# A change to a kernel

A Trainium2 kernel in Tile. Each change is traced through the code before it is run; then its result is given, and at the end why.

## The inputs

From the reference program:

~~~python
kernel_name = 'mk_adj_preln_d2_adj_512_5e125e'
~~~

The reference program's inputs, by name, type and shape:

~~~text
x: float32 [128, 128, 512]
adj: float32 [128, 128, 128]
L0_gnn_W1: float32 [1024, 512]
L0_gnn_b1: float32 [1024]
L0_gnn_gamma: float32 [1024]
L0_gnn_beta: float32 [1024]
L0_gnn_W2: float32 [512, 1024]
L0_gnn_b2: float32 [512]
L1_gnn_W: float32 [512, 1024]
~~~

## The kernel

This version passes the check below.

~~~python
from contextlib import ExitStack
import concourse.bass as bass
import concourse.tile as tile
from concourse import mybir
from concourse._compat import with_exitstack
FP = mybir.dt.float32
FR = mybir.dt.float32r
AF = mybir.ActivationFunctionType
ALU = mybir.AluOpType
AX = mybir.AxisListType
PSUM = bass.MemoryType.PSUM
DRAM = bass.MemoryType.DRAM
EPS_LN = 1e-5
EPS_DEG = 1e-6
TINY = 1.1754943508222875e-38
DOWN = 1.0 - 2.0**-13
ONE_UP = 1.0 + 2.0**-12
@with_exitstack
def gnn_kernel(
    ctx: ExitStack,
    tc: tile.TileContext,
    x: bass.AP,
    adj: bass.AP,
    w1t: bass.AP,
    b1: bass.AP,
    gamma: bass.AP,
    beta: bass.AP,
    w2t: bass.AP,
    b2: bass.AP,
    wt: bass.AP,
    out: bass.AP,
):
    nc = tc.nc
    N, C, D = x.shape
    DH = w1t.shape[1]
    P = 128
    B = 32
    Q = P // B
    KD, KH = D // P, DH // P
    assert C == P and D == 512 and DH == 2 * D
    ADD, SUB, MUL, MAX, AND = ALU.add, ALU.subtract, ALU.mult, ALU.max, ALU.bitwise_and
    copy = nc.scalar.activation
    const = ctx.enter_context(tc.tile_pool(name="const", bufs=1))
    pool = ctx.enter_context(tc.tile_pool(name="pool", bufs=1))
    dram = ctx.enter_context(tc.tile_pool(name="dram", bufs=3, space=DRAM))
    psum = ctx.enter_context(tc.tile_pool(name="psum", bufs=6, space=PSUM))
    def bank(name):
        return psum.tile([P, 512], FP, tag="w", name=name)
    def small_bank(name):
        return psum.tile([P, 512], FP, tag="n", name=name, bufs=2)
    b1_bc = const.tile([P, DH], FP, name="b1_bc")
    b2_bc = const.tile([P, D], FP, name="b2_bc")
    c0 = const.tile([P, D], FP, name="c0")
    gb = const.tile([P, 2, KH], FP, name="gb")
    eps = const.tile([P, 1], FP, name="eps")
    nc.vector.memset(eps, EPS_LN)
    def parts(tag, k, n):
        return {m: const.tile([P, k, n], FP, name=tag + m) for m in "hld"}
    w1, w2, w3 = parts("w1", KD, DH), parts("w2", KH, D), parts("w3", KD, DH)
    RAW = {}
    def raw(key, tag, chunks):
        RAW[key] = t = pool.tile([P, chunks, 512], FP, tag=tag, name="raw")
        return t
    def split_weight(w, key, ks, cols, eng):
        h, l, d = (w[m][:, ks, cols].bitcast(FR) for m in "hld")
        a = RAW.pop(key)
        copy(h, a, AF.Copy, scale=DOWN)
        eng.tensor_tensor(l, a, h, SUB)
        copy(l, l, AF.Copy, scale=4096.0)
        eng.tensor_tensor(d, l, h, SUB)
    HALVES = slice(0, 512), slice(512, 1024)
    PAIRS = tuple(slice(k, k + 2) for k in range(0, KH, 2))
    def load_w1():
        src = w1t.rearrange("(k p) h -> p k h", p=P)
        for half in range(2):
            for i in range(2):
                t = raw((1, half, i), ("r", "t1", "t2", "t3")[2 * half + i], 2)
                nc.scalar.dma_start(out=t, in_=src[:, PAIRS[i], HALVES[half]])
    def split_w1():
        for half in range(2):
            for i in range(2):
                split_weight(w1, (1, half, i), PAIRS[i], HALVES[half],
                             (nc.vector, nc.gpsimd)[half * i])
    W2_TILES = ((0, 2, "t1"), (2, 2, "t2"), (4, 2, "t3"), (6, 1, "h1"), (7, 1, "h2"))
    def load_w2():
        src = w2t.rearrange("(j k a) o -> j a k o", j=Q, a=B)
        for k, n, tag in W2_TILES:
            t = raw((2, k), tag, n)
            for j in range(Q):
                nc.sync.dma_start(out=t[B * j : B * (j + 1)], in_=src[j, :, k : k + n])
    def scale_w2():
        for k, n, _ in W2_TILES:
            for i in range(n):
                t = RAW[2, k][:, i, :]
                copy(t, t, AF.Copy, scale=vector_of(1, k + i))
    def split_w2():
        for k, n, _ in W2_TILES:
            split_weight(w2, (2, k), slice(k, k + n), slice(0, D), nc.vector)
    ROUNDS = tuple(tuple((c // KD, c % KD) for c in range(3 * i, min(3 * i + 3, 2 * KD)))
                   for i in range(3))
    def load_w3(i):
        src = wt.rearrange("(n j k a) o -> n j a k o", n=2, j=Q, a=B)
        for (half, k), tag in zip(ROUNDS[i], ("h1", "h2", "h3")):
            t = raw((3, half, k), tag, 1)
            for j in range(Q):
                nc.sync.dma_start(out=t[B * j : B * (j + 1), 0], in_=src[1 - half, j, :, k])
    def split_w3(i):
        for half, k in ROUNDS[i]:
            split_weight(w3, (3, half, k), slice(k, k + 1), HALVES[half], nc.gpsimd)
    def load_small():
        for dst, src in ((b1_bc, b1), (b2_bc, b2)):
            nc.sync.dma_start(out=dst, in_=src.partition_broadcast(P))
        for j in range(Q):
            for i, v in enumerate((beta, gamma)):
                nc.sync.dma_start(
                    out=gb[B * j : B * (j + 1), i].rearrange("a (l m) -> a l m", m=2),
                    in_=v.rearrange("(l a) (j m) -> j a l m", a=B, j=Q)[j])
    def vector_of(i, k):
        c = 2 * (k % 4) + k // 4
        return gb[:, i, c : c + 1]
    def chunk_of_w2(k):
        return RAW[2, k][:, 0, :] if k > 5 else RAW[2, k - k % 2][:, k % 2, :]
    def beta_row():
        pc = small_bank("pc")
        for k in range(KH):
            nc.tensor.matmul(pc, vector_of(0, k).to_broadcast([P, P]), chunk_of_w2(k),
                             start=(k == 0), stop=(k == KH - 1))
        nc.vector.tensor_copy(c0, pc)
    X, ADJ, ADJB, ANT = {}, {}, {}, {}
    def load_blocks(dst, src):
        for j in range(Q):
            nc.sync.dma_start(
                out=dst[B * j : B * (j + 1)].rearrange("b (i a) -> b i a", a=B),
                in_=src.rearrange("(i b) (j a) -> j b i a", b=B, a=B)[j],
            )
    def load_x(g):
        X[g] = pool.tile([P, D], FP, tag="x", name="x_t", bufs=6)
        nc.sync.dma_start(out=X[g], in_=x[g])
    def load_adj(g):
        ADJ[g] = pool.tile([P, P], FP, tag="adj", name="adj_t")
        nc.sync.dma_start(out=ADJ[g], in_=adj[g])
    def load_adjb(g):
        ADJB[g] = pool.tile([P, P], FP, tag="adjb", name="adjb", bufs=2)
        load_blocks(ADJB[g], adj[g])
    NM, SD, RS = {}, {}, {}
    def centre(key, sums, width):
        NM[key] = nm = pool.tile([P, 1], FP, tag=f"nm{key[0]}", name="nm", bufs=2)
        copy(nm, sums, AF.Copy, scale=-1.0 / width)
    def spread(key, src, junk, width):
        ss = pool.tile([P, 1], FP, tag=f"ss{key[0]}", name="ss", bufs=2)
        copy(junk, src, AF.Square, bias=NM[key], accum_out=ss)
        SD[key] = sd = pool.tile([P, 1], FP, tag=f"sd{key[0]}", name="sd", bufs=2)
        copy(sd, ss, AF.Sqrt, bias=eps, scale=1.0 / width)
    def sums(key, src, junk, width, func=AF.Identity):
        sm = pool.tile([P, 1], FP, tag=f"sm{key[0]}", name="sm", bufs=2)
        copy(junk, src, func, accum_out=sm)
        centre(key, sm, width)
    def scales(g, kind):
        key = kind, g
        RS[key] = rs = pool.tile([P, 2], FP, tag=f"rs{kind}", name="rs", bufs=2)
        nc.vector.reciprocal(rs[:, 0:1], SD.pop(key))
        nc.vector.tensor_tensor(rs[:, 1:2], NM.pop(key), rs[:, 0:1], MUL)
    def normalise(key, dst, src, func):
        rs = RS.pop(key)
        copy(dst, src, func, bias=rs[:, 1:2], scale=rs[:, 0:1])
    SB, HT, S, DN, H0, Z, PZ = ({} for _ in range(7))
    def mean_operator(g):
        a = ADJ.pop(g)
        deg = pool.tile([P, 1], FP, tag="deg", name="deg", bufs=2)
        nc.vector.tensor_reduce(deg, a, AX.X, ADD)
        nc.vector.tensor_scalar(deg, deg, EPS_DEG, None, MAX)
        nc.vector.reciprocal(deg, deg)
        nc.vector.tensor_scalar(a, a, deg, None, MUL)
        ADJ[g] = a
    def mean_out(g):
        ANT[g] = trip_out(ADJ.pop(g), "an")
    def mean_in(g):
        d = ANT[g]
        ANT[g] = pool.tile([P, P], FP, tag="anb", name="anb")
        load_blocks(ANT[g], d)
    def mean_transpose(g):
        anb = ANT[g]
        ANT[g] = pool.tile([P, P], FP, tag="ant", name="ant", bufs=4)
        nc.vector.transpose(ANT[g], anb)
    def incidence(g):
        HT[g] = at = pool.tile([P, P], FP, tag="ht", name="adjt")
        nc.vector.transpose(at, ADJB.pop(g))
        SB[g] = sb = pool.tile([P, P + 1], FP, tag="sb", name="sb")
        nc.vector.tensor_copy(sb[:, P : P + 1], at[:, 0:1])
        nc.vector.tensor_scalar(at, at, 0.0, None, ALU.not_equal)
        cnt = pool.tile([P, 1], FP, tag="cnt", name="cnt", bufs=2)
        nc.vector.tensor_reduce(cnt, at, AX.X, ADD)
        nc.vector.tensor_scalar(cnt, cnt, 1.0, None, MAX)
        nc.vector.reciprocal(cnt, cnt)
        nc.vector.tensor_scalar(sb[:, :P], at, cnt, None, MUL)
    def node_matrix(g):
        ps = small_bank("ps_s")
        nc.tensor.matmul(ps[:, : P + 1], HT.pop(g), SB.pop(g), start=True, stop=True)
        S[g] = pool.tile([P, P], FP, tag="s", name="s", bufs=4)
        copy(S[g], ps[:, :P], AF.Copy)
        inv = pool.tile([P, 1], FP, tag="inv", name="inv", bufs=2)
        w = ps[:, P : P + 1]
        nc.vector.tensor_scalar(inv, w, TINY, None, MAX)
        nc.vector.reciprocal(inv, inv)
        DN[g] = dn = pool.tile([P, 2], FP, tag="dinv", name="dinv", bufs=6)
        nc.vector.scalar_tensor_tensor(dn[:, 0:1], w, 0.0, inv, ALU.is_gt, MUL)
        nc.vector.tensor_scalar(dn[:, 1:2], dn[:, 0:1], ONE_UP, None, MUL)
    def x_sums(g):
        H0[g] = pool.tile([P, D], FP, tag="B", name="h0")
        sums((1, g), X[g], H0[g], D)
        spread((1, g), X[g], H0[g], D)
    def x_norm(g):
        normalise((1, g), H0[g], X[g], AF.Relu)
    def residual(g):
        nc.gpsimd.tensor_tensor(X[g], X[g], H0[g], ADD)
        nc.gpsimd.tensor_tensor(X[g], X[g], b2_bc, ADD)
    def conv1_nodes(g):
        PZ[g] = z = small_bank("pz")
        for k in range(KD):
            nc.tensor.matmul(z[:, k * P : (k + 1) * P], H0[g][:, k * P : (k + 1) * P], S[g],
                             start=True, stop=True)
    def conv1_high(g):
        Z[g] = z = pool.tile([P, 3, KD, P], FP, tag="z", name="z")
        h, l, d = (z[:, i].rearrange("p k c -> p (k c)").bitcast(FR) for i in range(3))
        pz = PZ.pop(g)
        copy(h, pz, AF.Copy, scale=DOWN)
        def low():
            nc.vector.tensor_tensor(l, pz, h, SUB)
        def rest():
            nc.vector.scalar_tensor_tensor(d, h, 2.0**-12, l, MUL, SUB)
        PZ[g] = low, rest
    def conv1_low(g):
        PZ[g][0]()
    def conv1_rest(g):
        PZ.pop(g)[1]()
        z = Z[g].bitcast(FR)
        Z[g] = [lambda k, i=i: z[:, i, k, :] for i in range(3)]
    def product(left, w, kk, cols, main=None, name="p"):
        wr = [w[m].bitcast(FR) for m in "hld"]
        pm, pd = bank(name + "m"), bank(name + "d")
        for i in range(2):
            for k in range(kk):
                nc.tensor.matmul(pm, left[i](k), wr[i][:, k, cols], start=(i == 0 and k == 0),
                                 stop=(i == 1 and k == kk - 1))
        main(pm)
        for k in range(kk):
            nc.tensor.matmul(pd, left[2](k), wr[2][:, k, cols], start=(k == 0),
                             stop=(k == kk - 1), skip_group_check=True)
        return pd
    R, PR, NT, N_LEFT, G, PG, PY, H3, H3T, H_LEFT, GB, PB, OP = ({} for _ in range(13))
    def conv1_weights(g, half):
        if half == 0:
            R[g] = pool.tile([P, DH], FP, tag="r", name="r")
        cols = HALVES[half]
        r, dn = R[g][:, cols], DN[g]
        PR[g, half] = product(Z[g], w1, KD, cols,
                              lambda pm: copy(r, pm, AF.Copy, scale=dn[:, 1:2]), "r")
    def conv1_out(g, half):
        cols = HALVES[half]
        r, dn = R[g][:, cols], DN[g]
        nc.vector.scalar_tensor_tensor(r, PR.pop((g, half)), dn[:, 0:1], r, MUL, ADD)
        nc.gpsimd.tensor_tensor(r, r, b1_bc[:, cols], ADD)
    def inner_sums(g):
        sums((2, g), R[g], R[g], DH, AF.Relu)
        spread((2, g), R[g], pool.tile([P, DH], mybir.dt.bfloat16, tag="hbt", name="junk"), DH)
    def inner_norm(g):
        normalise((2, g), R[g], R[g], AF.Identity)
    def trip_out(src, name):
        d = dram.tile(list(src.shape), FP, tag=name + "d", name=name + "_scratch")
        nc.sync.dma_start(out=d, in_=src)
        return d
    def trip_in(d, tag, name):
        width = d.shape[1]
        t = pool.tile([P, Q, width // P, B], FP, tag=tag, name=name + "b")
        for j in range(Q):
            nc.sync.dma_start(out=t[B * j : B * (j + 1)].rearrange("b i k a -> b i (k a)"),
                              in_=d.rearrange("(i b) (j e) -> j b i e", b=B, j=Q)[j])
        return t
    def turned(t, tag, name):
        nt = pool.tile([P, t.shape[2], P], FP, tag=tag, name=name + "t")
        nc.vector.transpose(nt.rearrange("p k (i b) -> p k i b", b=B),
                            t.rearrange("p i k a -> p k i a"))
        return nt
    def inner_out(g):
        NT[g] = trip_out(R.pop(g), "n")
    def inner_in(g):
        NT[g] = trip_in(NT[g], "t2", "n")
    SPLIT = {}
    def split_high(key, a, tags):
        h, l, d = ([list(a.shape), FP, tag, key[0] + m] for tag, m in zip(tags, "hld"))
        def part(shape, dtype, tag, name):
            return pool.tile(shape, dtype, tag=tag, name=name).bitcast(FR)
        h = part(*h)
        copy(h, a, AF.Copy, scale=DOWN)
        def low():
            SPLIT[key] = part(*l)
            nc.gpsimd.tensor_tensor(SPLIT[key], a, h, SUB)
        def rest():
            low = SPLIT.pop(key)
            t = part(*d)
            nc.vector.scalar_tensor_tensor(t, h, 2.0**-12, low, MUL, SUB)
            return [lambda k, v=v: v[:, k, :] for v in (h, low, t)]
        return low, rest
    def inner_turn(g):
        NT[g] = turned(NT[g], "t1", "n")
    def inner_high(g):
        NT[g] = split_high(("n", g), NT[g], ("t3", "t2", "t1"))
    def inner_low(g):
        NT[g][0]()
    def inner_rest(g):
        N_LEFT[g] = NT.pop(g)[1]()
    def conv2_weights(g):
        G[g] = t = pool.tile([P, D], FP, tag="A", name="g")
        PG[g] = product(N_LEFT.pop(g), w2, KH, slice(0, D),
                        lambda pm: copy(t, pm, AF.Copy, scale=ONE_UP), "g")
    def conv2_weights_out(g):
        nc.vector.tensor_tensor(G[g], PG.pop(g), G[g], ADD)
    def conv2_bias(g):
        nc.gpsimd.tensor_tensor(G[g], G[g], c0, ADD)
    def conv2_nodes(g):
        PY[g] = py = small_bank("py")
        nc.tensor.matmul(py, S.pop(g), G.pop(g), start=True, stop=True)
    def conv2_out(g):
        nc.vector.scalar_tensor_tensor(X[g], PY.pop(g), DN.pop(g)[:, 0:1], X[g], MUL, ADD)
    def layer1_sums(g):
        H3[g] = pool.tile([P, D], FP, tag="A", name="h3")
        sums((3, g), X[g], H3[g], D)
        spread((3, g), X[g], H3[g], D)
    def layer1_norm(g):
        normalise((3, g), H3[g], X[g], AF.Relu)
    def layer1_trip_out(g):
        H3T[g] = trip_out(H3.pop(g), "h")
    def layer1_trip_in(g):
        H3T[g] = trip_in(H3T[g], "hbt", "h")
    def layer1_turn(g):
        H3T[g] = turned(H3T[g], "h1", "h")
    def layer1_high(g):
        H3T[g] = split_high(("h", g), H3T[g], ("h2", "h3", "h1"))
    def layer1_low(g):
        H3T[g][0]()
    def layer1_rest(g):
        H_LEFT[g] = H3T.pop(g)[1]()
    def layer1_mean(g):
        GB[g] = t = pool.tile([P, D], FP, tag="B", name="gb_t")
        PB[g] = product(H_LEFT[g], w3, KD, slice(0, 512),
                        lambda pm: copy(t, pm, AF.Copy, scale=ONE_UP), "b")
    def layer1_mean_out(g):
        nc.vector.tensor_tensor(GB[g], PB.pop(g), GB[g], ADD)
    def layer1_self(g):
        o = pool.tile([P, D], FP, tag="A", name="o")
        OP[g] = o, product(H_LEFT.pop(g), w3, KD, slice(512, 1024),
                           lambda pm: copy(o, pm, AF.Copy, scale=ONE_UP), "a")
    def aggregate(g):
        nc.tensor.matmul(OP[g][1], ANT.pop(g), GB.pop(g), start=False, stop=True,
                         skip_group_check=True)
    def finish(g):
        o, pd = OP.pop(g)
        nc.vector.tensor_tensor(o, pd, o, ADD)
        nc.vector.scalar_tensor_tensor(X[g], o, 0.0, X[g], MAX, ADD)
        nc.sync.dma_start(out=out[g], in_=X.pop(g))
    def step(s):
        def do(f, g, *a):
            if 0 <= g < N:
                f(g, *a)
        do(load_x, s + 2)
        do(load_adjb, s + 3)
        do(load_adj, s)
        do(conv2_bias, s - 2)
        do(residual, s + 1)
        do(layer1_rest, s - 3)
        do(conv1_weights, s, 0)
        do(inner_turn, s - 1)
        do(conv1_out, s, 0)
        do(inner_high, s - 1)
        do(inner_low, s - 1)
        do(conv2_nodes, s - 2)
        do(conv2_out, s - 2)
        do(mean_operator, s)
        do(mean_out, s)
        do(conv1_weights, s, 1)
        do(conv1_out, s, 1)
        do(conv1_nodes, s + 1)
        do(layer1_sums, s - 2)
        do(scales, s - 2, 3)
        do(conv1_high, s + 1)
        do(layer1_norm, s - 2)
        do(layer1_trip_out, s - 2)
        do(mean_in, s)
        do(inner_rest, s - 1)
        do(conv1_low, s + 1)
        do(layer1_mean, s - 3)
        do(layer1_mean_out, s - 3)
        do(conv1_rest, s + 1)
        do(inner_sums, s)
        do(layer1_self, s - 3)
        do(scales, s, 2)
        do(inner_norm, s)
        do(layer1_trip_in, s - 2)
        do(inner_out, s)
        do(aggregate, s - 3)
        do(finish, s - 3)
        do(x_sums, s + 2)
        do(incidence, s + 2)
        do(scales, s + 2, 1)
        do(x_norm, s + 2)
        do(conv2_weights, s - 1)
        do(layer1_turn, s - 2)
        do(layer1_high, s - 2)
        do(layer1_low, s - 2)
        do(mean_transpose, s)
        do(inner_in, s)
        do(conv2_weights_out, s - 1)
        do(node_matrix, s + 2)
    with tc.manual_schedule():
        load_w1()
        load_x(0)
        load_adjb(0)
        load_x(1)
        load_adjb(1)
        load_small()
        for g in range(2):
            incidence(g)
            node_matrix(g)
        x_sums(0)
        scales(0, 1)
        x_norm(0)
        conv1_nodes(0)
        conv1_high(0)
        conv1_low(0)
        conv1_rest(0)
        residual(0)
        x_sums(1)
        scales(1, 1)
        x_norm(1)
        split_w1()
        load_adjb(2)
        load_w2()
        step(0)
        beta_row()
        scale_w2()
        split_w2()
        load_w3(0)
        split_w3(0)
        step(1)
        load_w3(1)
        split_w3(1)
        load_w3(2)
        split_w3(2)
        for s in range(2, N + 3):
            step(s)
_OUT = ((128, 128, 512), "float32")
def kernel(x, adj, L0_gnn_W1, L0_gnn_b1, L0_gnn_gamma, L0_gnn_beta, L0_gnn_W2, L0_gnn_b2, L1_gnn_W):
    import numpy as np
    import concourse.bacc as bacc
    from concourse.bass_utils import run_bass_kernel_spmd
    given = {
        "x": np.asarray(x),
        "adj": np.asarray(adj),
        "w1t": np.asarray(L0_gnn_W1).T,
        "b1": np.asarray(L0_gnn_b1),
        "gamma": np.asarray(L0_gnn_gamma).reshape(-1, 128).T,
        "beta": np.asarray(L0_gnn_beta).reshape(-1, 128).T,
        "w2t": np.asarray(L0_gnn_W2).T,
        "b2": np.asarray(L0_gnn_b2),
        "wt": np.asarray(L1_gnn_W).T,
    }
    nc = bacc.Bacc("TRN2", target_bir_lowering=False, num_devices=1)
    arrays, args = {}, []
    for name, a in given.items():
        a = np.ascontiguousarray(a)
        arrays[f"in_{name}_dram"] = a
        args.append(nc.dram_tensor(f"in_{name}_dram", a.shape, mybir.dt.from_np(a.dtype), kind="ExternalInput").ap())
    shape, dtype = _OUT
    args.append(nc.dram_tensor("out_dram", shape, mybir.dt.from_np(np.dtype(dtype)), kind="ExternalOutput").ap())
    with tile.TileContext(nc) as tc:
        gnn_kernel(tc, *args)
    r = run_bass_kernel_spmd(nc, [arrays], core_ids=[0])
    return r.results[0]["out_dram"]
~~~

## The check

Each version is built for the chip and then run in the instruction-level simulator with its race detector on. The run must end, and the outputs must be finite and agree with the reference within bounds. A version can fail by a data race, a semaphore race, a deadlock, NaN or inf, wrong values, a read of memory that it has not written, or a refusal by the build. The simulator fills memory that was never written with NaN and refuses most reads of bytes that still belong to an earlier tile. Tile gives a tile its slot at its first write; tiles of one tag take their slots in the order in which the code first writes them, while other ready work may be reordered; a deadlock over slots is found when the kernel is built.

## Change 1, to the kernel above

~~~diff
--- before.py
+++ after.py
@@ -40,6 +40,7 @@
     assert C == P and D == 512 and DH == 2 * D
     ADD, SUB, MUL, MAX, AND = ALU.add, ALU.subtract, ALU.mult, ALU.max, ALU.bitwise_and
     copy = nc.scalar.activation
+    HALVES = slice(0, 512), slice(512, 1024)
     const = ctx.enter_context(tc.tile_pool(name="const", bufs=1))
     pool = ctx.enter_context(tc.tile_pool(name="pool", bufs=1))
     dram = ctx.enter_context(tc.tile_pool(name="dram", bufs=3, space=DRAM))
@@ -54,82 +55,76 @@
     gb = const.tile([P, 2, KH], FP, name="gb")
     eps = const.tile([P, 1], FP, name="eps")
     nc.vector.memset(eps, EPS_LN)
-    def parts(tag, k, n):
-        return {m: const.tile([P, k, n], FP, name=tag + m) for m in "hld"}
-    w1, w2, w3 = parts("w1", KD, DH), parts("w2", KH, D), parts("w3", KD, DH)
+    def parts(tag):
+        return {m: const.tile([P, KH, 512], FP, name=tag + m) for m in "hld"}
+    w1, w2, w3 = parts("w1"), parts("w2"), parts("w3")
     RAW = {}
-    def raw(key, tag, chunks):
-        RAW[key] = t = pool.tile([P, chunks, 512], FP, tag=tag, name="raw")
-        return t
-    def split_weight(w, key, ks, cols, eng):
-        h, l, d = (w[m][:, ks, cols].bitcast(FR) for m in "hld")
-        a = RAW.pop(key)
-        copy(h, a, AF.Copy, scale=DOWN)
-        eng.tensor_tensor(l, a, h, SUB)
-        copy(l, l, AF.Copy, scale=4096.0)
-        eng.tensor_tensor(d, l, h, SUB)
-    HALVES = slice(0, 512), slice(512, 1024)
-    PAIRS = tuple(slice(k, k + 2) for k in range(0, KH, 2))
-    def load_w1():
+    class Chunks:
+        def __init__(self, w, k, n, tag):
+            self.raw = pool.tile([P, n, 512], FP, tag=tag, name="raw")
+            self.h, self.l, self.d = (w[m][:, k : k + n].bitcast(FR) for m in "hld")
+        def high(self):
+            copy(self.h, self.raw, AF.Copy, scale=DOWN)
+        def low(self, eng):
+            eng.tensor_tensor(self.l, self.raw, self.h, SUB)
+        def scale(self, eng=nc.scalar):
+            if eng is nc.scalar:
+                copy(self.l, self.l, AF.Copy, scale=4096.0)
+            else:
+                eng.tensor_scalar(self.l, self.l, 4096.0, None, MUL)
+        def rest(self, eng):
+            eng.tensor_tensor(self.d, self.l, self.h, SUB)
+        def split(self, eng):
+            self.high()
+            self.low(eng)
+            self.scale(nc.vector)
+            self.rest(eng)
+    def load_w1(half, i, queue):
         src = w1t.rearrange("(k p) h -> p k h", p=P)
-        for half in range(2):
-            for i in range(2):
-                t = raw((1, half, i), ("r", "t1", "t2", "t3")[2 * half + i], 2)
-                nc.scalar.dma_start(out=t, in_=src[:, PAIRS[i], HALVES[half]])
-    def split_w1():
-        for half in range(2):
-            for i in range(2):
-                split_weight(w1, (1, half, i), PAIRS[i], HALVES[half],
-                             (nc.vector, nc.gpsimd)[half * i])
-    W2_TILES = ((0, 2, "t1"), (2, 2, "t2"), (4, 2, "t3"), (6, 1, "h1"), (7, 1, "h2"))
-    def load_w2():
-        src = w2t.rearrange("(j k a) o -> j a k o", j=Q, a=B)
-        for k, n, tag in W2_TILES:
-            t = raw((2, k), tag, n)
-            for j in range(Q):
-                nc.sync.dma_start(out=t[B * j : B * (j + 1)], in_=src[j, :, k : k + n])
-    def scale_w2():
-        for k, n, _ in W2_TILES:
-            for i in range(n):
-                t = RAW[2, k][:, i, :]
-                copy(t, t, AF.Copy, scale=vector_of(1, k + i))
-    def split_w2():
-        for k, n, _ in W2_TILES:
-            split_weight(w2, (2, k), slice(k, k + n), slice(0, D), nc.vector)
-    ROUNDS = tuple(tuple((c // KD, c % KD) for c in range(3 * i, min(3 * i + 3, 2 * KD)))
-                   for i in range(3))
-    def load_w3(i):
+        c = RAW[1, half, i] = Chunks(w1, KD * half + 2 * i, 2, ("r", "t1", "t2", "t3")[2 * half + i])
+        queue.dma_start(out=c.raw, in_=src[:, 2 * i : 2 * i + 2, HALVES[half]])
+    W2_TILES = {6: (1, "h1"), 7: (1, "h2"), 0: (1, "h3"), 1: (1, "A"), 2: (2, "t1"), 4: (2, "t2")}
+    def load_w2(k):
+        n, tag = W2_TILES[k]
+        c = RAW[2, k] = Chunks(w2, k, n, tag)
+        for j in range(Q):
+            nc.sync.dma_start(
+                out=c.raw[B * j : B * (j + 1)],
+                in_=w2t.rearrange("(j k a) o -> j a k o", j=Q, a=B)[j, :, k : k + n])
+    def scale_w2(k):
+        for i in range(W2_TILES[k][0]):
+            t = RAW[2, k].raw[:, i, :]
+            nc.vector.tensor_scalar(t, t, vector_of(1, k + i), None, MUL)
+    def load_w3(c, tag):
         src = wt.rearrange("(n j k a) o -> n j a k o", n=2, j=Q, a=B)
-        for (half, k), tag in zip(ROUNDS[i], ("h1", "h2", "h3")):
-            t = raw((3, half, k), tag, 1)
-            for j in range(Q):
-                nc.sync.dma_start(out=t[B * j : B * (j + 1), 0], in_=src[1 - half, j, :, k])
-    def split_w3(i):
-        for half, k in ROUNDS[i]:
-            split_weight(w3, (3, half, k), slice(k, k + 1), HALVES[half], nc.gpsimd)
-    def load_small():
-        for dst, src in ((b1_bc, b1), (b2_bc, b2)):
-            nc.sync.dma_start(out=dst, in_=src.partition_broadcast(P))
+        RAW[3, c] = r = Chunks(w3, c, 1, tag)
+        for j in range(Q):
+            nc.sync.dma_start(out=r.raw[B * j : B * (j + 1), 0], in_=src[1 - c // KD, j, :, c % KD])
+    def load_bias(dst, src):
+        nc.sync.dma_start(out=dst, in_=src.partition_broadcast(P))
+    def load_affine():
         for j in range(Q):
             for i, v in enumerate((beta, gamma)):
-                nc.sync.dma_start(
+                nc.gpsimd.dma_start(
                     out=gb[B * j : B * (j + 1), i].rearrange("a (l m) -> a l m", m=2),
                     in_=v.rearrange("(l a) (j m) -> j a l m", a=B, j=Q)[j])
     def vector_of(i, k):
         c = 2 * (k % 4) + k // 4
         return gb[:, i, c : c + 1]
-    def chunk_of_w2(k):
-        return RAW[2, k][:, 0, :] if k > 5 else RAW[2, k - k % 2][:, k % 2, :]
-    def beta_row():
-        pc = small_bank("pc")
-        for k in range(KH):
-            nc.tensor.matmul(pc, vector_of(0, k).to_broadcast([P, P]), chunk_of_w2(k),
-                             start=(k == 0), stop=(k == KH - 1))
-        nc.vector.tensor_copy(c0, pc)
+    BETA = {}
+    def beta_row(k):
+        if not BETA:
+            BETA[0] = small_bank("pc")
+        n = W2_TILES[k][0]
+        for i in range(n):
+            nc.tensor.matmul(BETA[0], vector_of(0, k + i).to_broadcast([P, P]), RAW[2, k].raw[:, i, :],
+                             start=(k + i == 6), stop=(k + i == 5))
+    def beta_out():
+        nc.vector.tensor_copy(c0, BETA[0])
     X, ADJ, ADJB, ANT = {}, {}, {}, {}
-    def load_blocks(dst, src):
+    def load_blocks(dst, src, queue=nc.sync):
         for j in range(Q):
-            nc.sync.dma_start(
+            queue.dma_start(
                 out=dst[B * j : B * (j + 1)].rearrange("b (i a) -> b i a", a=B),
                 in_=src.rearrange("(i b) (j a) -> j b i a", b=B, a=B)[j],
             )
@@ -139,9 +134,9 @@
     def load_adj(g):
         ADJ[g] = pool.tile([P, P], FP, tag="adj", name="adj_t")
         nc.sync.dma_start(out=ADJ[g], in_=adj[g])
-    def load_adjb(g):
+    def load_adjb(g, queue=nc.sync):
         ADJB[g] = pool.tile([P, P], FP, tag="adjb", name="adjb", bufs=2)
-        load_blocks(ADJB[g], adj[g])
+        load_blocks(ADJB[g], adj[g], queue)
     NM, SD, RS = {}, {}, {}
     def centre(key, sums, width):
         NM[key] = nm = pool.tile([P, 1], FP, tag=f"nm{key[0]}", name="nm", bufs=2)
@@ -211,9 +206,9 @@
         spread((1, g), X[g], H0[g], D)
     def x_norm(g):
         normalise((1, g), H0[g], X[g], AF.Relu)
-    def residual(g):
-        nc.gpsimd.tensor_tensor(X[g], X[g], H0[g], ADD)
-        nc.gpsimd.tensor_tensor(X[g], X[g], b2_bc, ADD)
+    def residual(g, eng=nc.gpsimd):
+        eng.tensor_tensor(X[g], X[g], H0[g], ADD)
+        eng.tensor_tensor(X[g], X[g], b2_bc, ADD)
     def conv1_nodes(g):
         PZ[g] = z = small_bank("pz")
         for k in range(KD):
@@ -235,16 +230,18 @@
         PZ.pop(g)[1]()
         z = Z[g].bitcast(FR)
         Z[g] = [lambda k, i=i: z[:, i, k, :] for i in range(3)]
-    def product(left, w, kk, cols, main=None, name="p"):
+    def product(left, w, k0, kk, main, name, between=None):
         wr = [w[m].bitcast(FR) for m in "hld"]
         pm, pd = bank(name + "m"), bank(name + "d")
         for i in range(2):
             for k in range(kk):
-                nc.tensor.matmul(pm, left[i](k), wr[i][:, k, cols], start=(i == 0 and k == 0),
+                nc.tensor.matmul(pm, left[i](k), wr[i][:, k0 + k, :], start=(i == 0 and k == 0),
                                  stop=(i == 1 and k == kk - 1))
         main(pm)
+        if between:
+            between()
         for k in range(kk):
-            nc.tensor.matmul(pd, left[2](k), wr[2][:, k, cols], start=(k == 0),
+            nc.tensor.matmul(pd, left[2](k), wr[2][:, k0 + k, :], start=(k == 0),
                              stop=(k == kk - 1), skip_group_check=True)
         return pd
     R, PR, NT, N_LEFT, G, PG, PY, H3, H3T, H_LEFT, GB, PB, OP = ({} for _ in range(13))
@@ -253,7 +250,7 @@
             R[g] = pool.tile([P, DH], FP, tag="r", name="r")
         cols = HALVES[half]
         r, dn = R[g][:, cols], DN[g]
-        PR[g, half] = product(Z[g], w1, KD, cols,
+        PR[g, half] = product(Z[g], w1, KD * half, KD,
                               lambda pm: copy(r, pm, AF.Copy, scale=dn[:, 1:2]), "r")
     def conv1_out(g, half):
         cols = HALVES[half]
@@ -309,10 +306,11 @@
         NT[g][0]()
     def inner_rest(g):
         N_LEFT[g] = NT.pop(g)[1]()
-    def conv2_weights(g):
+    def conv2_weights(g, between):
+        PG[g] = product(N_LEFT.pop(g), w2, 0, KH, lambda pm: PY.update({g: pm}), "g", between)
+    def conv2_main(g):
         G[g] = t = pool.tile([P, D], FP, tag="A", name="g")
-        PG[g] = product(N_LEFT.pop(g), w2, KH, slice(0, D),
-                        lambda pm: copy(t, pm, AF.Copy, scale=ONE_UP), "g")
+        copy(t, PY.pop(g), AF.Copy, scale=ONE_UP)
     def conv2_weights_out(g):
         nc.vector.tensor_tensor(G[g], PG.pop(g), G[g], ADD)
     def conv2_bias(g):
@@ -342,14 +340,16 @@
         H_LEFT[g] = H3T.pop(g)[1]()
     def layer1_mean(g):
         GB[g] = t = pool.tile([P, D], FP, tag="B", name="gb_t")
-        PB[g] = product(H_LEFT[g], w3, KD, slice(0, 512),
+        PB[g] = product(H_LEFT[g], w3, 0, KD,
                         lambda pm: copy(t, pm, AF.Copy, scale=ONE_UP), "b")
     def layer1_mean_out(g):
         nc.vector.tensor_tensor(GB[g], PB.pop(g), GB[g], ADD)
     def layer1_self(g):
+        OP[g] = product(H_LEFT.pop(g), w3, KD, KD, lambda pm: PB.update({g: pm}), "a")
+    def layer1_self_main(g):
         o = pool.tile([P, D], FP, tag="A", name="o")
-        OP[g] = o, product(H_LEFT.pop(g), w3, KD, slice(512, 1024),
-                           lambda pm: copy(o, pm, AF.Copy, scale=ONE_UP), "a")
+        copy(o, PB.pop(g), AF.Copy, scale=ONE_UP)
+        OP[g] = o, OP[g]
     def aggregate(g):
         nc.tensor.matmul(OP[g][1], ANT.pop(g), GB.pop(g), start=False, stop=True,
                          skip_group_check=True)
@@ -358,95 +358,208 @@
         nc.vector.tensor_tensor(o, pd, o, ADD)
         nc.vector.scalar_tensor_tensor(X[g], o, 0.0, X[g], MAX, ADD)
         nc.sync.dma_start(out=out[g], in_=X.pop(g))
-    def step(s):
+    def step(s, extra={}):
         def do(f, g, *a):
             if 0 <= g < N:
                 f(g, *a)
-        do(load_x, s + 2)
-        do(load_adjb, s + 3)
-        do(load_adj, s)
+            for x in extra.get(f.__name__ + "".join(map(str, a)), ()):
+                x()
+        def between():
+            do(aggregate, s - 3)
+        do(layer1_low, s - 3)
         do(conv2_bias, s - 2)
+        do(conv1_weights, s, 0)
+        do(conv1_out, s, 0)
+        do(layer1_rest, s - 3)
         do(residual, s + 1)
-        do(layer1_rest, s - 3)
-        do(conv1_weights, s, 0)
-        do(inner_turn, s - 1)
-        do(conv1_out, s, 0)
-        do(inner_high, s - 1)
-        do(inner_low, s - 1)
-        do(conv2_nodes, s - 2)
-        do(conv2_out, s - 2)
         do(mean_operator, s)
         do(mean_out, s)
         do(conv1_weights, s, 1)
         do(conv1_out, s, 1)
+        do(conv2_nodes, s - 2)
+        do(conv2_out, s - 2)
+        do(inner_turn, s - 1)
         do(conv1_nodes, s + 1)
         do(layer1_sums, s - 2)
+        do(inner_high, s - 1)
+        do(inner_low, s - 1)
         do(scales, s - 2, 3)
+        do(mean_in, s)
         do(conv1_high, s + 1)
+        do(layer1_mean, s - 3)
         do(layer1_norm, s - 2)
         do(layer1_trip_out, s - 2)
-        do(mean_in, s)
+        do(conv1_low, s + 1)
+        do(conv1_rest, s + 1)
+        do(layer1_mean_out, s - 3)
+        do(layer1_self, s - 3)
+        do(inner_sums, s)
         do(inner_rest, s - 1)
-        do(conv1_low, s + 1)
-        do(layer1_mean, s - 3)
-        do(layer1_mean_out, s - 3)
-        do(conv1_rest, s + 1)
-        do(inner_sums, s)
-        do(layer1_self, s - 3)
+        do(layer1_trip_in, s - 2)
+        do(layer1_self_main, s - 3)
         do(scales, s, 2)
+        do(incidence, s + 2)
         do(inner_norm, s)
-        do(layer1_trip_in, s - 2)
         do(inner_out, s)
-        do(aggregate, s - 3)
+        if 0 <= s - 1 < N:
+            conv2_weights(s - 1, between)
+        else:
+            between()
         do(finish, s - 3)
+        do(load_adjb, s + 4)
+        do(load_adj, s + 1)
+        do(inner_in, s)
+        do(load_x, s + 3)
         do(x_sums, s + 2)
-        do(incidence, s + 2)
+        do(layer1_turn, s - 2)
         do(scales, s + 2, 1)
+        do(conv2_main, s - 1)
         do(x_norm, s + 2)
-        do(conv2_weights, s - 1)
-        do(layer1_turn, s - 2)
+        do(conv2_weights_out, s - 1)
         do(layer1_high, s - 2)
-        do(layer1_low, s - 2)
         do(mean_transpose, s)
-        do(inner_in, s)
-        do(conv2_weights_out, s - 1)
         do(node_matrix, s + 2)
-    with tc.manual_schedule():
-        load_w1()
+    def head():
+        copy(eps_root, eps, AF.Sqrt)
         load_x(0)
-        load_adjb(0)
+        load_adjb(0, nc.scalar)
+        for half in range(2):
+            for i in range(2):
+                load_w1(half, i, nc.sync)
+        load_affine()
+        load_bias(b1_bc, b1)
+        load_adjb(1)
         load_x(1)
-        load_adjb(1)
-        load_small()
-        for g in range(2):
-            incidence(g)
-            node_matrix(g)
+        load_bias(b2_bc, b2)
+        for k in (6, 7, 0, 1):
+            load_w2(k)
+        load_adj(0)
         x_sums(0)
+        incidence(0)
         scales(0, 1)
+        RAW[1, 0, 0].high()
         x_norm(0)
+        node_matrix(0)
+        RAW[1, 0, 1].high()
+        RAW[1, 0, 0].low(nc.vector)
+        RAW[1, 0, 1].low(nc.gpsimd)
         conv1_nodes(0)
+        RAW[1, 0, 0].scale()
         conv1_high(0)
+        RAW[1, 0, 1].scale()
         conv1_low(0)
         conv1_rest(0)
-        residual(0)
+        RAW[1, 0, 0].rest(nc.vector)
+        RAW[1, 0, 1].rest(nc.gpsimd)
+        RAW[1, 1, 0].high()
+        RAW[1, 1, 1].high()
+        RAW[1, 1, 0].low(nc.vector)
+        RAW[1, 1, 1].low(nc.gpsimd)
+        RAW[1, 1, 0].scale()
+        conv1_weights(0, 0)
+        RAW[1, 1, 1].scale()
+        RAW[1, 1, 0].rest(nc.vector)
+        RAW[1, 1, 1].rest(nc.gpsimd)
+        residual(0, nc.vector)
+        conv1_out(0, 0)
+        load_x(2)
+        load_w2(2)
+        load_w2(4)
+        incidence(1)
         x_sums(1)
+        conv1_weights(0, 1)
+        node_matrix(1)
         scales(1, 1)
         x_norm(1)
-        split_w1()
+        conv1_out(0, 1)
         load_adjb(2)
-        load_w2()
-        step(0)
-        beta_row()
-        scale_w2()
-        split_w2()
-        load_w3(0)
-        split_w3(0)
-        step(1)
-        load_w3(1)
-        split_w3(1)
-        load_w3(2)
-        split_w3(2)
-        for s in range(2, N + 3):
+        load_adjb(3)
+        incidence(2)
+        for k in (6, 7, 0, 1):
+            beta_row(k)
+        conv1_nodes(1)
+        conv1_high(1)
+        node_matrix(2)
+        for k in (2, 4):
+            beta_row(k)
+        for k in (6, 7, 0, 1):
+            scale_w2(k)
+        inner_sums(0)
+        conv1_low(1)
+        conv1_rest(1)
+        residual(1, nc.vector)
+        scales(0, 2)
+        inner_norm(0)
+        inner_out(0)
+        for k in (2, 4):
+            scale_w2(k)
+        beta_out()
+        for k in W2_TILES:
+            RAW[2, k].high()
+            RAW[2, k].low(nc.vector)
+            RAW[2, k].scale(nc.vector)
+            if k != 4:
+                RAW[2, k].rest(nc.gpsimd)
+        mean_operator(0)
+        inner_in(0)
+        mean_out(0)
+        load_x(3)
+        load_adjb(4)
+        conv1_weights(1, 0)
+        conv1_out(1, 0)
+        x_sums(2)
+        conv1_weights(1, 1)
+        scales(2, 1)
+        x_norm(2)
+        conv1_out(1, 1)
+        inner_turn(0)
+        inner_high(0)
+        inner_low(0)
+        conv1_nodes(2)
+        conv1_high(2)
+        RAW[2, 4].rest(nc.vector)
+        inner_rest(0)
+        conv2_weights(0, lambda: None)
+        inner_sums(1)
+        conv1_low(2)
+        conv1_rest(2)
+        incidence(3)
+        node_matrix(3)
+        scales(1, 2)
+        inner_norm(1)
+        inner_out(1)
+        load_adj(1)
+        mean_in(0)
+        for c, tag in zip(range(3), ("h1", "h2", "h3")):
+            load_w3(c, tag)
+        residual(2)
+        conv2_main(0)
+        conv2_weights_out(0)
+        mean_operator(1)
+        mean_out(1)
+        x_sums(3)
+        scales(3, 1)
+        x_norm(3)
+        inner_in(1)
+        mean_in(1)
+        load_adj(2)
+        load_x(4)
+        load_adjb(5)
+        mean_transpose(0)
+        mean_transpose(1)
+    eps_root = const.tile([P, 1], FP, name="eps_root")
+    with tc.manual_schedule():
+        def load(*cs):
+            return [lambda c=c, t=t: load_w3(c, t) for c, t in zip(cs, ("h1", "h2", "h3"))]
+        def split(*cs):
+            return [lambda c=c: RAW[3, c].split(nc.vector) for c in cs]
+        head()
+        step(2, {
+            "conv1_out0": split(0, 1, 2) + load(3, 4, 5),
+            "inner_low": split(3, 4, 5) + load(6, 7),
+            "inner_rest": split(6, 7),
+        })
+        for s in range(3, N + 3):
             step(s)
 _OUT = ((128, 128, 512), "float32")
 def kernel(x, adj, L0_gnn_W1, L0_gnn_b1, L0_gnn_gamma, L0_gnn_beta, L0_gnn_W2, L0_gnn_b2, L1_gnn_W):
~~~

### Trace

1. The diff, in order.
 - `HALVES` moves up. `parts` makes every weight part `[P, KH, 512]`.
 - `Chunks` replaces `raw` and `split_weight`, with raw tiles on tags r, t1, t2, t3, h1, h2, h3, A.
 - `load_w2`, `scale_w2`, `load_w3` and `beta_row` become per-chunk. `beta_row` keeps one tile `BETA[0]` on PSUM tag "n" across calls, and `beta_out` reads it.
 - `load_blocks`, `load_adjb` and `residual` gain a queue or engine argument.
 - `product` takes `k0`, a name and a `between` hook.
 - `conv2_weights` and `layer1_self` are split from their evacuations, `conv2_main` and `layer1_self_main`.
 - `step` is reordered and gains `extra`. A long `head()` does the work of steps 0 and 1. `eps_root` is new.

2. Weight layout. w1 was `[P, 4, 1024]`, 16 KiB per partition, and is now `[P, 8, 512]`, also 16 KiB. w2 and w3 likewise stay at 16 KiB. `Chunks(w1, KD * half + 2 * i, 2, ...)` fills chunks 0..7, and `product(Z[g], w1, KD * half, KD, ...)` reads 0..3 or 4..7. For w3, c // 4 selects the half and `layer1_self` reads from `k0 = KD`. The indices agree. `eps_root` adds one column; no sizeable growth.

3. Names. `eps_root` is assigned before `head()` is called, so the closure finds it. `conv2_weights` stores pm in `PY[g]`, and `conv2_main` pops it before `conv2_nodes(g)` writes `PY[g]` a step later. `layer1_self` stores pm in `PB[g]` after `layer1_mean_out` popped the earlier value. `OP[g]` becomes a tuple in `layer1_self_main`, ahead of `between()` calling `aggregate`. All close.

4. SBUF raw tags. r: RAW[1,0,0] is last read by `low(nc.vector)`, before `conv1_weights(0, 0)` writes R[0]. t1: RAW[1,0,1], then w2 chunk 2, then `inner_turn(0)`. t2: RAW[1,1,0], then w2 chunk 4, then `inner_in(0)`, which follows that chunk's `low`. The later `RAW[2, 4].rest` reads only the w2 parts. A: w2 chunk 1, then G[0]. Every last read comes earlier in the code.

5. SBUF operation tags. B: `residual(1)` precedes `x_sums(2)` and `residual(2)` precedes `x_sums(3)`. z: `conv1_weights(0, 1)` precedes `conv1_high(1)`. adjb with 2 slots: loads 0, 1; incidence 0, 1; loads 2, 3; incidence 2; load 4; incidence 3; load 5. x with 6 slots: `load_x(s + 3)` follows `finish(s - 3)`, so X[s-2]..X[s+3] are six. These close.

6. Tag anb has one slot, yet `mean_in(1)` is written before `mean_transpose(0)`. Is this a cycle? The DMA of `mean_in(1)` waits on the sync queue for the Vector transpose of 0. That transpose needs only `mean_in(0)`, already queued ahead. Vector work between them is the `x_sums(3)` group's `scales(3, 1)`, whose X[3] was loaded long before. Sync waits for Vector and Vector does not wait for the blocked entry. No cycle across engines.

7. PSUM tag "w", 6 slots. In a step, `conv1_weights` takes 2, pm freed by its own Scalar copy and pd at `conv1_out`, twice. `layer1_mean` takes 2, freed. `layer1_self` takes 2, with pm freed by `layer1_self_main` and pd held to `finish`. `conv2_weights` takes 2 more. At most 3 are live in written order. Aggregate uses `start=False` into its own bank, and no other start touches that bank. Closes.

8. PSUM tag "n": `small_bank` has `bufs=2`, and together with the six "w" banks this makes all eight. Head order: ps_s(0) is taken and read in `node_matrix(0)`. pz(0) is taken by `conv1_nodes(0)` and read last by `conv1_low(0)`. ps_s(1) is taken and read in `node_matrix(1)`. Both slots are then free again once those reads finish.

9. Next in the head:
 - `for k in (6, 7, 0, 1): beta_row(k)` first writes `BETA[0]`. One slot is held until `beta_out()`.
 - `conv1_nodes(1)` first writes pz(1). The second slot is held.
 - `conv1_high(1)` only copies the high part. Its closure `low` still reads pz: `nc.vector.tensor_tensor(l, pz, h, SUB)`, run by `conv1_low(1)` further down.
 - `node_matrix(2)` calls `small_bank("ps_s")` and its matmul is the first write of a third tile of the tag.
 With 2 slots, which release lets this matmul go?

10. Release of pc. It needs `nc.vector.tensor_copy(c0, BETA[0])`, which depends on the accumulation ending with `stop=(k + i == 5)`, in `for k in (2, 4): beta_row(k)`. Those matmuls stand after `node_matrix(2)` on the Tensor engine. If the engine keeps the written order, a blocked `node_matrix(2)` matmul keeps them from running.

11. Release of pz(1). It needs the Vector subtraction of `conv1_low(1)`. Ahead of it in the Vector stream stand `node_matrix(2)`'s own `nc.vector.tensor_scalar(inv, w, TINY, None, MAX)`, the reciprocal, and the two operations filling dn. These read the third PSUM tile. If the Vector stream keeps the written order, `conv1_low(1)` waits behind a read of the matmul that waits for pz(1)'s slot. The Scalar stream is held too: `copy(S[g], ps[:, :P], AF.Copy)` of g=2 stands before `inner_sums(0)`.

12. Could a reorder open it? The code stands under `tc.manual_schedule()`. If written order holds per engine, both exits in steps 10 and 11 are closed. A scheduler moving the ready `conv1_low(1)` ahead of the blocked Vector reads would break the cycle; its operands pz(1) and h are ready. The printed lines do not rule this out entirely, but the context's name points to the written order.

13. Did the old code meet this? Its `beta_row` ended with its own `tensor_copy(c0, pc)`, so pc was never held over another "n" tile. Within `step`, `conv1_low` preceded `node_matrix`. The same is true of the new `step`: `conv2_out` precedes `conv1_nodes`, and `conv1_rest` precedes `node_matrix`. Only the head has three live tiles.

14. Remaining places. `extra` keys "conv1_out0", "inner_low" and "inner_rest" match `f.__name__` plus arguments. w3 chunks 0–2 are split before 3–5 reuse h1–h3, and 6 and 7 are split before `layer1_turn(0)` takes h1. `scale_w2(k)` follows `beta_row(k)` for every chunk, so beta uses unscaled weights. `RAW[2, 4].rest(nc.vector)` precedes `conv2_weights(0, ...)`. GpSimd touches only SBUF in the new calls. No fault here.

15. Weighing. One fault stands: pc, pz(1) and ps_s(2) need three slots of a tag that has two, and both releases lie behind the blocked matmul on the Tensor and Vector streams. It is met while slots are assigned, before any value exists. The forecast is a slot deadlock found by the build, with the remaining doubt resting on step 12.

Verdict before the run: it deadlocks (chance of passing: 10 in 100).

### Result

The version deadlocked.

~~~text
DeadlockException: Deadlock detected!
Tile ps_s_311 (needed by I-312, InstMatmult from kernel.py::193) is waiting for a slot of tag 'n' of pool 'psum' (bufs=2); all of that tag's slots are held by pc_299, pz_304.
If the tiles on a line above must be live at the same time, raise bufs= for their tag or give some of them another tag.
  line 588, in kernel: with tile.TileContext(nc) as tc:
~~~

## Trying a fix

Steps 9 to 11 found this. The message's `pc_299` is `BETA[0]`, `pz_304` is pz(1), and `ps_s_311`, needed by I-312, is the tile of `node_matrix(2)`; tag 'n' has bufs=2. The repair must place that call after `conv1_low(1)`.

~~~diff
--- before.py
+++ after.py
@@ -480,5 +480,4 @@
         conv1_nodes(1)
         conv1_high(1)
-        node_matrix(2)
         for k in (2, 4):
             beta_row(k)
@@ -488,4 +487,5 @@
         conv1_low(1)
         conv1_rest(1)
+        node_matrix(2)
         residual(1, nc.vector)
         scales(0, 2)
~~~

`conv1_low(1)` ends pz(1) before ps_s(2) is written, so with pc two "n" tiles are live. `node_matrix(2)` still precedes `incidence(3)`, which reuses ht and sb, and `conv1_nodes(2)`, which reads S[2]; no tile is added. The main remaining risk is a fault hidden behind this one, such as `mean_in(1)` written ahead of `mean_transpose(0)` on the single anb slot, though separate engine streams should let that pass. Chance of passing: 82 in 100.

The patched version passed the check.

The pass confirms that `node_matrix(2)`, placed after `conv1_low(1)` and `conv1_rest(1)`, clears the deadlock, and that the check finds no second fault behind it; the patched version was not run on a chip. It gives up the chance to form `S[2]` ahead of `inner_sums(0)`. Finishing the beta row through `beta_out()` before `conv1_nodes(1)` is another place to mend, untested. The try's "must" is therefore too strong: it suffices that pc or pz(1) can be released before the first write of ps_s(2).

## Why change 1 failed

The message gives the deciding rule: a tile waits while all slots of its tag are held. That written order binds under `tc.manual_schedule()` is likely, read from the name and the result.

Before the change, `beta_row` ended with its own `tensor_copy(c0, pc)`, and each head `node_matrix` came either before the first `conv1_nodes` or, in `step`, after `conv1_low`.

On a chip. The build stops while the instructions are being ordered, so no program exists and nothing reaches a chip.

The trace in hindsight. The forecast was right, and steps 9 to 11 decided it.

Step 6 is false where it says "Vector work between them is the `x_sums(3)` group's `scales(3, 1)`". From `mean_in(0)` to `mean_transpose(0)` the Vector stream also holds `conv2_weights_out(0)` and `mean_operator(1)`. Neither needs `mean_in(1)` or anything queued on sync behind it: the latter needs only `load_adj(1)`, queued ahead of `mean_in(1)`, and the former needs the results of `conv2_weights(0)` and `conv2_main(0)`. So the step's finding of no cycle stands. The patched version keeps that order and passed.

Step 12 left open, as a guess about the builder, whether `conv1_low(1)` could be moved ahead. The result settles that it was not.

Step 11 says of the four Vector operations that "These read the third PSUM tile". Only the first `tensor_scalar` and the `scalar_tensor_tensor` read `w`; the reciprocal and the last `tensor_scalar` read `inv` and `dn`. The first of the four is enough to block the stream.

To carry over. When a change keeps a tile open longer, as a helper split into several calls does, list the first write and last read of every tile of that tag in written order under `tc.manual_schedule()`. Count the live tiles against `bufs` at each first write, taking the last read from the closure that really performs it. A count above `bufs` is not yet a deadlock: ask whether some release can run without passing the blocked write or work that depends on it. `mean_in(1)` stands before `mean_transpose(0)` on the single anb slot and still passes, because the transpose does not wait for it; here both releases stood behind `node_matrix(2)`.
